# A change to a kernel

A Trainium2 kernel in raw Bass for eight cores. Each change is traced through the code before it is run; then its result is given, and at the end why.

## The inputs

From the reference program:

~~~python
kernel_name = 'mk_vit_tower_cls_d1_tok_img512_d41d87'
~~~

The reference program's inputs, by name, type and shape, before any split over the cores:

~~~text
x: float32 [16, 32, 32, 29]
cls_tok: float32 [1, 1, 512]
L0_tok_W: float32 [29, 512]
L0_attn_log_lambda: float32 [128]
L0_attn_B: float32 [128, 512]
L0_attn_C: float32 [512, 128]
L0_attn_log_dt: float32 []
L0_ffn_Wa: float32 [3, 160, 160]
L0_ffn_ba: float32 [3, 160]
L0_ffn_Ws: float32 [3, 160, 160]
L0_ffn_bs: float32 [3, 160]
~~~

## The kernel

This version passes the check below. Parts that the changes do not touch are left out, as marked.

~~~python
import math
from contextlib import ExitStack
import numpy as np
import concourse.bass as bass
from concourse import mybir
F32 = mybir.dt.float32
F32R = mybir.dt.float32r
BF16 = mybir.dt.bfloat16
I32 = mybir.dt.int32
ALU = mybir.AluOpType
ACT = mybir.ActivationFunctionType
AX = mybir.AxisListType
P = 128
CORES = 8
GROUP = 512
SLOTS = 80
SLOT_BASE = 1024.0
BLK = 32
NB = P // BLK
EPS = 1e-5
HALF = 0.5
OPC_ADD, ALU_LO, OP_START, NIB_A = 25, 16, 10, 0
IN_OP = OP_START + OPC_ADD
X_OP = 80 + OPC_ADD
FIELDS, NIB = 4, 16
RESULT = 100
OUT_LO, RES_END = 128, 192
DELTA = 2 * NIB + 1
NFEAT = 9
PIPE_ROWS = 2 * NFEAT
KF = 64
MAGIC = 1.5 * 2.0 ** 23
C_IDENT, C_TRI, C_NTRI, C_SLOT, C_NIBW, C_HOT, C_VAR, C_ROW, C_END = np.cumsum(
    [0, P, P, P, SLOTS, FIELDS * NIB, NIB, 8, 1]).tolist()
F_MAIN, F_MAIN_REM, F_REM_MAIN, F_REM, F_W3, F_B3, F_END = np.cumsum([0, 2 * P, 2 * BLK, 2 * P, P, 3 * BLK, 1]).tolist()
def position_table(seq_len, d_model):
    position = np.arange(seq_len, dtype=np.float32)[:, None]
    div_term = np.exp(np.arange(0, d_model, 2, dtype=np.float32) * (-math.log(10000.0) / d_model))
    pe = np.zeros((seq_len, d_model), dtype=np.float32)
    pe[:, 0::2] = np.sin(position * div_term)
    pe[:, 1::2] = np.cos(position * div_term)
    return pe
def constants(pe, batch):
    k = np.zeros((P, C_END), np.float32)
    i = np.arange(P)
    k[:, C_IDENT:C_TRI] = np.eye(P)
    k[:, C_TRI:C_NTRI] = i[:, None] <= i[None, :]
    k[:, C_NTRI:C_SLOT] = -(i[:, None] >= i[None, :]).astype(np.float32)
    k[:, C_SLOT:C_NIBW] = SLOT_BASE + np.arange(SLOTS)
    k[:, C_NIBW:C_HOT] = np.tile(NIB - np.arange(NIB), FIELDS)
    k[:, C_HOT:C_VAR] = np.arange(NIB)
    wide = pe.astype(np.float64)
    k[:, C_VAR:C_ROW] = wide.var(axis=1).reshape(8, P).T
    k[:, C_ROW] = i < batch
    return k
def after(eng, sem, count):
    if count > 0:
        eng.wait_ge(sem, count)
def vit_layer(nc, x_rep, x_nat, bw, lam, consts, peT_in, pe, wc, cls, ffn, wf, out):
    BATCH, D = out.shape[0], out.shape[2]
    TOK = out.shape[1] - 1
    NS = P
    F = x_nat.shape[1]
    GT = GROUP
    TPG = GT // P
    TILES = TOK // P
    G = BATCH * TOK // GT
    HALVES = TILES // TPG
    DC = D // P
    RG = NS + BLK
    WARM, WARM_MORE = 7, 3
    assert D == 512 and F <= BLK - 1 and TILES == 2 * TPG
    def tiles(g):
        return TPG + 1 if g == 1 else TPG
    def tile0(g):
        return TPG * ((g - 1) // BATCH)
    def h_index(g, c):
        return c if g == 1 else 1 + TPG * (g - 1) + c
# ... lines 79 to 82 left out
    PASSES = G + len(more)
    STORES = G + 3
    ctx = ExitStack()
    with ctx:
        def sb(name, shape, dt=F32):
            return ctx.enter_context(nc.sbuf_tensor(name, shape, dt))
        def sem(name):
            return ctx.enter_context(nc.semaphore(name))
        BW = sb("BW", [P, DC, RG])
        W4T = sb("W4T", [P, DC, NB, BLK])
        lam_sb = sb("lam_sb", [P, 2 + NS + TILES])
        t_col = lam_sb[:, 2 + NS:]
        log_decay = sb("log_decay", [P, 2 + NS])
        k_sb = sb("k_sb", [P, C_END])
        ident, tri = k_sb[:, C_IDENT:C_TRI], k_sb[:, C_TRI:C_NTRI]
        slot_no, hot = k_sb[:, C_SLOT:C_NIBW], k_sb[:, C_HOT:C_VAR]
        nib_w = k_sb[:, C_NIBW:C_HOT]
        var_pe = k_sb[:, C_VAR:C_ROW]
        row_mask = k_sb[:, C_ROW:C_END]
        ntri_bf = sb("ntri_bf", [P, P], BF16)
        ones_bf = sb("ones_bf", [P, P], BF16)
        mean_ones = sb("mean_ones", [P, P])
        ones5 = sb("ones5", [P, TPG + 1])
# ... lines 106 to 108 left out
        pe_u = sb("pe_u", [P, TILES, RG])
        wc_sb = sb("wc_sb", [P, 2 * D])
        W4, CT = wc_sb[:, 0:D], wc_sb[:, D:2 * D]
        w_x = sb("w_x", [P, D], F32R)
        w_mean = sb("w_mean", [P, BLK])
        r_x = sb("r_x", [P, RG], F32R)
        t_row = sb("t_row", [P, TOK])
        decayT = sb("decayT", [P, TOK])
        inv_decay = sb("inv_decay", [P, TILES, NS])
        cls_sb = sb("cls_sb", [P, D + DC])
        cls_st, cls_mv, cls_ve, cls_sd = (sb(n, [P, w]) for n, w in (("cls_st", 6), ("cls_mv", 2), ("cls_ve", 1), ("cls_sd", 1)))
        root_of_one = sb("root_of_one", [P, 1])
        cls_r = sb("cls_r", [P, 4])
        clsT = sb("clsT", [P, DC])
        carry_cls = sb("carry_cls", [P, 1])
# ... lines 124 to 134 left out
        xT = sb("xT", [P, G, GT], F32R)
        x_in = sb("x_in", [P, G, TPG, F])
        q_prod = sb("q_prod", [P, TPG, F])
        q_sum, ve1, sd1 = sb("q_sum", [P, TPG]), sb("ve1", [P, TPG]), sb("sd1", [P, TPG])
        rs1 = sb("rs1", [P, 4, TPG])
        state_in = sb("state_in", [P, 2, TPG, NS])
        carry = sb("carry", [P, G, TPG])
        stateT = sb("stateT", [P, 2, GT])
        ALL = 1 + TPG * G
        h1 = sb("h1", [P, ALL, D])
        o_sb = sb("o_sb", [P, ALL, D])
        h_sum, h_neg, h_sq = (sb(n, [P, ALL]) for n in ("h_sum", "h_neg", "h_sq"))
        ve2, sd2, thr = (sb(n, [P, TPG + 1]) for n in ("ve2", "sd2", "thr"))
# ... lines 148 to 152 left out
        marks, both = sb("marks", [P, TPG + 1, 3]), sb("both", [P, TPG + 1, 2])
# ... lines 154 to 173 left out
        bank = [ctx.enter_context(nc.psum_tensor(f"bank{n}", [P, 512], F32)) for n in range(8)]
        ps_scan = bank[2]
# ... lines 176 to 181 left out
        ld_peT = [sem(f"ld_peT{n}") for n in range(TILES // 2)]
        ld_pe = [sem(f"ld_pe{n}") for n in range(TILES // 2)]
        ld_xr = [sem(f"ld_xr{n}") for n in range(3)]
        ld_xn = [sem(f"ld_xn{n}") for n in range(3)]
        ones_ready, w_mean_ready, w_mean_sum, w_centred, r_ready, r_part, r_split = (
            sem(n) for n in ("ones_ready", "w_mean_ready", "w_mean_sum", "w_centred", "r_ready", "r_part", "r_split"))
        lam_exp, ld_step, clip_done, decay_exp, inv_ready, t_ready = (
            sem(n) for n in ("lam_exp", "ld_step", "clip_done", "decay_exp", "inv_ready", "t_ready"))
        cls_step, cls_root, clsT_ready, cls_state, cls_ready = (
            sem(n) for n in ("cls_step", "cls_root", "clsT_ready", "cls_state", "cls_ready"))
        pe_proj, pe_copied = sem("pe_proj"), sem("pe_copied")
        w_hi, w_split, wf_hi, wf_split, rows_zeroed, bf_ready = (
            sem(n) for n in ("w_hi", "w_split", "wf_hi", "wf_split", "rows_zeroed", "bf_ready"))
        first_hi, first_split, x_hi, x_split, u_ready, w_doubled = (
            sem(n) for n in ("first_hi", "first_split", "x_hi", "x_split", "u_ready", "w_doubled"))
        var_summed, var_shifted, ve1_ready, sd1_ready = (sem(n) for n in ("var_summed", "var_shifted", "ve1_ready", "sd1_ready"))
        root1 = [sem(f"root1_{n}") for n in range(4)]
        state_scaled, scan_ready, carry_ready, stateT_ready = (
            sem(n) for n in ("state_scaled", "scan_ready", "carry_ready", "stateT_ready"))
        h_ready, h_added, h_centre, h_squared, ve2_ready, sd2_ready, scale_done, o_scaled = (
            sem(n) for n in ("h_ready", "h_added", "h_centre", "h_squared", "ve2_ready", "sd2_ready", "scale_done", "o_scaled"))
        root2 = [sem(f"root2_{n}") for n in range(4)]
        thr_step, thr_ready, marks_done, row_masked, both_done, masks_done, active_done, sum_done = (
            sem(n) for n in ("thr_step", "thr_ready", "marks_done", "row_masked", "both_done", "masks_done", "active_done", "sum_done"))
        hits_done, max_done, nib_done, op_step, op_done, op_hi, op_split, feat_done, rows_ready = (
# ... lines 207 to 218 left out
        def u_tile(c):
            return bank[0][:, c * RG:(c + 1) * RG] if c < TPG - 1 else bank[1][:, 0:RG]
        def ps_pe(k):
            return bank[(3 if k < TPG else 5) + k % 2][:, 0:RG]
        def own(g):
            return slice(h_index(g, 0), h_index(g, 0) + tiles(g))
        def rows_of(g):
            first = 1 + P * tile0(g)
            return out[(g - 1) % BATCH, first:first + GT, :].rearrange("(c p) d -> p c d", p=P)
        @block.sync
        def _(sp):
            def load_x(part, groups):
                a, b = groups
                sp.dma_start(xr[:, a:b, :], x_rep[:, a * GT:b * GT].rearrange("p (g n) -> p g n", n=GT)
                             ).then_inc(ld_xr[part], 16)
                sp.dma_start(x_in[:, a:b, :, :],
                             x_nat[a * GT:b * GT, :].rearrange("(g c p) f -> p g c f", p=P, c=TPG)).then_inc(ld_xn[part], 16)
            def load_peT(n):
                sp.dma_start(peT[:, 2 * n:2 * n + 2, :, :], peT_in[:, 2 * n:2 * n + 2, :, :]).then_inc(ld_peT[n], 16)
            def load_pe(n):
                sp.dma_start(pe_sb[:, 2 * n:2 * n + 2, :],
                             pe[2 * P * n:2 * P * (n + 1), :].rearrange("(c p) d -> p c d", p=P)).then_inc(ld_pe[n], 16)
            sp.dma_start(lam_sb[:, :], lam).then_inc(ld_lam, 16)
            sp.dma_start(BW[:, :, :], bw).then_inc(ld_bw, 16)
            load_peT(0)
            sp.dma_start(xr[:, 0, :], x_rep[:, 0:GT]).then_inc(ld_xr[0], 16)
            load_peT(1)
            sp.dma_start(k_sb[:, :], consts).then_inc(ld_k, 16)
            sp.dma_start(x_in[:, 0, :, :], x_nat[0:GT, :].rearrange("(c p) f -> p c f", p=P)).then_inc(ld_xn[0], 16)
            sp.dma_start(cls_sb[:, :], cls).then_inc(ld_cls, 16)
            sp.dma_start(wc_sb[:, :], wc).then_inc(ld_wc, 16)
            load_pe(0)
            load_x(1, (1, 2))
            load_peT(2)
            load_pe(1)
            sp.dma_start(wf_sb[:, :, :], wf).then_inc(ld_wf, 16)
            load_peT(3)
            sp.dma_start(ffn_sb[:, :], ffn).then_inc(ld_ffn, 16)
            load_pe(2)
            load_pe(3)
            load_x(2, (2, G))
            for g in range(1, G):
                sp.wait_ge(o_done, g)
                sp.dma_start(rows_of(g), o_sb[:, h_index(g, 0):h_index(g, TPG), :]).then_inc(o_stored, 16)
                if g == 1:
                    sp.dma_start(out[:, 0, :], o_sb[0:BATCH, TPG, :]).then_inc(o_stored, 16)
            sp.wait_ge(o_scaled, G)
            mine = slice(h_index(G, 0), h_index(G, TPG))
            for cols in (slice(0, OUT_LO), slice(RES_END, D)):
                sp.dma_start(rows_of(G)[:, :, cols], o_sb[:, mine, cols]).then_inc(o_stored, 16)
            sp.wait_ge(o_done, G)
            sp.dma_start(rows_of(G)[:, :, OUT_LO:RES_END], o_sb[:, mine, OUT_LO:RES_END]).then_inc(o_stored, 16)
            sp.wait_ge(o_stored, 16 * STORES)
            sp.wait_ge(over_ready, 1)
            again = sp.value_load(over_flag[0:1, 0:1], min_val=0, max_val=1)
            with sp.If(again > 0):
                sp.wait_ge(o_done, PASSES)
                for g in range(1, G + 1):
                    sp.dma_start(rows_of(g)[:, :, OUT_LO:RES_END],
                                 o_sb[:, h_index(g, 0):h_index(g, TPG), OUT_LO:RES_END]).then_inc(o_restored, 16)
                sp.dma_start(out[:, 0, :], o_sb[0:BATCH, TPG, :]).then_inc(o_restored, 16)
                sp.wait_ge(o_restored, 16 * (G + 1))
            sp.nop()
        @block.gpsimd
        def _(pool):
            g_ = nc.gpsimd
            g_.iota(t_row[:, :], pattern=[[1, TOK]], base=1, channel_multiplier=0,
                    allow_small_or_imprecise_dtypes=True).then_inc(t_ready, 1)
            g_.memset(ones_bf[:, :], 1.0)
            pool.wait_ge(ld_bw, 16)
            g_.tensor_copy(BW2[:, :, 0:NS], BW[:, :, 0:NS])
            g_.tensor_scalar(BW2[:, :, NS:RG], BW[:, :, NS:RG], 2.0, None, ALU.mult).then_inc(w_doubled, 1)
            g_.memset(feat_rows[:, :, :].bitcast(F32), 0.0).then_inc(rows_zeroed, 1)
            pool.wait_ge(rows_zeroed, 1)
            def split_x(g):
                pool.wait_ge(ld_xr[min(g - 1, 2)], 16)
                g_.tensor_scalar(xT[:, g - 1, :], xr[:, g - 1, :], 1.0, None, ALU.mult).then_inc(x_hi, 1)
                pool.wait_ge(x_hi, g - 1)
                g_.tensor_tensor(xT[64:P, g - 1, :], xr[64:P, g - 1, :], xT[64:P, g - 1, :].bitcast(F32), ALU.subtract
                                 ).then_inc(x_split, 1)
                pool.wait_ge(x_split, g - 1)
            split_x(2)
            pool.wait_ge(ld_k, 16)
            g_.tensor_copy(ntri_bf[:, :], k_sb[:, C_NTRI:C_SLOT]).then_inc(bf_ready, 1)
            pool.wait_ge(bf_ready, 1)
            pool.wait_ge(wf_hi, 1)
            r = slice(BLK, KF)
            g_.tensor_tensor(w_feat[r, :, :], wf_sb[r, :, :], w_feat[r, :, :].bitcast(F32), ALU.subtract).then_inc(wf_split, 1)
            pool.wait_ge(wf_split, 1)
            for g in range(1, G + 1):
                if g + 2 <= G:
                    split_x(g + 2)
                nt, T, mine = tiles(g), slice(0, tiles(g)), own(g)
                pool.wait_ge(root2[3], g)
                g_.tensor_scalar(out_scale[:, mine], rs2[:, 3, T], 1.0, None, ALU.add)
                g_.tensor_tensor(out_bias[:, mine], h_neg[:, mine], rs2[:, 3, T], ALU.mult).then_inc(scale_done, 1)
                g_.tensor_tensor(op_c[:, T, :], h1[:, mine, X_OP:X_OP + 2], h_neg[:, mine].unsqueeze(2).to_broadcast([P, nt, 2]), ALU.add
                                 ).then_inc(op_step, 1)
                pool.wait_ge(op_step, g)
                g_.tensor_tensor(op_y[:, T, :], op_c[:, T, :], rs2[:, 3, T].unsqueeze(2).to_broadcast([P, nt, 2]), ALU.mult
                                 ).then_inc(op_done, 1)
                pool.wait_ge(op_done, g)
                after(pool, rows_ready, g - 1)
                g_.tensor_copy(feat[:, T, 4:8:2], op_y[:, T, :]).then_inc(op_hi, 1)
                pool.wait_ge(op_hi, g)
                g_.tensor_tensor(feat[:, T, 5:8:2], op_y[:, T, :], feat[:, T, 4:8:2].bitcast(F32), ALU.subtract).then_inc(op_split, 1)
                if g < G:
                    pool.wait_ge(slot_done, g)
                    after(pool, gather_ready, g - 2)
                    after(pool, selT_ready, g - 2)
                    for c in range(nt):
                        ins = g_.tensor_scalar(sel[:, g % 2, c, :], slot_no, slot_of[:, h_index(g, c):h_index(g, c) + 1], None, ALU.is_equal)
                    ins.then_inc(sel_ready, 1)
        @block.scalar
        def _(act):
            a = nc.scalar
            act.wait_ge(ld_lam, 16)
            a.activation(lam_sb[:, 0:2 + NS], lam_sb[:, 0:2 + NS], ACT.Exp).then_inc(lam_exp, 1)
            for n in range(HALVES):
                mine = slice(TPG * n, TPG * (n + 1))
                act.wait_ge(clip_done, 2 * n + 1)
                a.activation(inv_decay[:, mine, :], inv_decay[:, mine, :], ACT.Exp, scale=-1.0).then_inc(decay_exp, 1)
                act.wait_ge(clip_done, 2 * n + 2)
                a.activation(decayT[:, GT * n:GT * (n + 1)], decayT[:, GT * n:GT * (n + 1)], ACT.Exp).then_inc(decay_exp, 1)
                if n == 0:
                    act.wait_ge(ld_xr[0], 16)
                    a.copy(xT[:, 0, :], xr[:, 0, :]).then_inc(first_hi, 1)
            def copy_pe(k):
                act.wait_ge(pe_proj, k + 1)
                a.copy(pe_u[:, k, :], ps_pe(k)).then_inc(pe_copied, 1)
            def sqrt1(g):
                act.wait_ge(ve1_ready, g)
                a.activation(sd1[:, :], ve1[:, :], ACT.Sqrt).then_inc(sd1_ready, 1)
            def sqrt2(g):
                act.wait_ge(ve2_ready, g)
                a.activation(sd2[:, 0:tiles(g)], ve2[:, 0:tiles(g)], ACT.Sqrt).then_inc(sd2_ready, 1)
            def square(g, c):
                i = h_index(g, c)
                act.wait_ge(h_added, i + 1)
                a.activation(o_sb[:, i, :], h1[:, i, :], ACT.Square, bias=h_sum[:, i:i + 1], scale=-float(D), accum_out=h_sq[:, i:i + 1]
                             ).then_inc(h_squared, 1)
# ... lines 360 to 374 left out
            def hidden1(n):
                act.wait_ge(l1_ready, n)
                a.activation(hid1[:, 0:4, :], ps_hid, ACT.Relu).then_inc(relu1, 1)
                act.wait_ge(l1_rem_ready, n)
                a.activation(hid1[:, 4, :], ps_c[:, 0:SLOTS], ACT.Relu).then_inc(relu1_rem, 1)
            def copy_selT(n):
                act.wait_ge(selT_ready, n)
                after(act, spread_ready, n - 1)
                a.copy(selT[:, 0:TPG, :], ps_sel[0:SLOTS, :].rearrange("p (c t) -> p c t", t=P)).then_inc(selT_copied, 1)
            def hidden2(n):
                act.wait_ge(l2_ready, n)
                after(act, y3_parts, n - 1)
                a.activation(hid2[:, :, :], ps_hid[:, 0:3, :], ACT.Relu).then_inc(relu2, 1)
            def bias_y3(n):
                act.wait_ge(ld_ffn, 16)
                act.wait_ge(y3_parts, n)
                after(act, y3_ready, n - 1)
                a.activation(y3[:, :], ps_c[0:3 * BLK, 0:SLOTS], ACT.Identity, bias=b3).then_inc(y3_biased, 1)
# ... lines 393 to 460 left out
        def _(dve):
            v = nc.vector
            v.memset(mean_ones[:, :], 1.0 / D).then_inc(ones_ready, 1)
            v.memset(ones5[:, :], 1.0)
            v.memset(feat[:, :, NFEAT - 1:NFEAT].bitcast(F32), 1.0)
            dve.wait_ge(lam_exp, 1)
            v.tensor_scalar(log_decay[:, :], lam_sb[:, 0:2 + NS], lam_sb[:, 1:2], -1.0, ALU.mult, ALU.mult).then_inc(ld_step, 1)
            dve.wait_ge(ld_step, 1)
            v.tensor_scalar(log_decay[:, :], log_decay[:, :], 0.0, None, ALU.min).then_inc(ld_step, 1)
            def clip(n):
                for c in range(TPG * n, TPG * (n + 1)):
                    ins = v.tensor_scalar(inv_decay[:, c, :], log_decay[:, 2:2 + NS], t_col[:, c:c + 1], -30.0, ALU.mult, ALU.max)
                ins.then_inc(clip_done, 1)
            def clip_turned(n):
                cols = slice(GT * n, GT * (n + 1))
                v.tensor_scalar(decayT[:, cols], t_row[:, cols], log_decay[:, 0:1], -30.0, ALU.mult, ALU.max
                                ).then_inc(clip_done, 1)
            dve.wait_ge(ld_step, 2)
            clip(0)
            dve.wait_ge(w_mean_ready, 1)
            v.reduce_sum(w_mean[:, :], bank[6][:, 0:DC * BLK].rearrange("p (c f) -> p f c", c=DC), axis=AX.X).then_inc(w_mean_sum, 1)
            dve.wait_ge(w_mean_sum, 1)
            v.tensor_tensor(W4T[:, :, :, :], BW[:, :, NS:RG].unsqueeze(2).to_broadcast([P, DC, NB, BLK]),
                            w_mean[:, :].unsqueeze(1).unsqueeze(1).to_broadcast([P, DC, NB, BLK]), ALU.subtract
                            ).then_inc(w_centred, 1)
            dve.wait_ge(t_ready, 1)
            clip_turned(0)
            clip(1)
            clip_turned(1)
            dve.wait_ge(first_hi, 1)
            v.tensor_tensor(xT[64:P, 0, :], xr[64:P, 0, :], xT[64:P, 0, :].bitcast(F32), ALU.subtract).then_inc(first_split, 1)
            dve.wait_ge(decay_exp, 1)
            v.tensor_scalar(inv_decay[:, 0:TPG, :], inv_decay[:, 0:TPG, :], 1e6, None, ALU.min).then_inc(inv_ready, 1)
            dve.wait_ge(r_ready, 1)
            v.tensor_copy(r_x[:, :], bank[5][:, 0:RG]).then_inc(r_part, 1)
            dve.wait_ge(r_part, 1)
            for r in (slice(BLK, 2 * BLK), slice(3 * BLK, P)):
                v.tensor_tensor(r_x[r, :], bank[5][r, 0:RG], r_x[r, :].bitcast(F32), ALU.subtract).then_inc(r_split, 1)
            dve.wait_ge(decay_exp, 3)
            v.tensor_scalar(inv_decay[:, TPG:TILES, :], inv_decay[:, TPG:TILES, :], 1e6, None, ALU.min).then_inc(inv_ready, 1)
            def cls_mean():
                dve.wait_ge(ld_cls, 16)
                v.bn_stats(cls_st[:, :], cls_sb[:, 0:D]).then_inc(cls_step, 1)
                dve.wait_ge(cls_step, 1)
                v.bn_aggr(cls_mv[:, :], cls_st[:, :]).then_inc(cls_step, 1)
                dve.wait_ge(cls_step, 2)
                v.tensor_scalar(clsT[:, :], cls_sb[:, D:D + DC], cls_mv[:, 0:1], None, ALU.subtract).then_inc(clsT_ready, 1)
                v.tensor_scalar(cls_ve[:, :], cls_mv[:, 1:2], EPS, None, ALU.add).then_inc(cls_step, 1)
            def cls_norm(k):
                if k == 0:
                    dve.wait_ge(cls_root, 1)
                    v.reciprocal(cls_r[:, 0:1], cls_sd[:, :]).then_inc(cls_step, 1)
                elif k == 1:
                    dve.wait_ge(cls_step, 4)
                    v.tensor_tensor(cls_r[:, 1:2], cls_r[:, 0:1], cls_r[:, 0:1], ALU.mult).then_inc(cls_step, 1)
                elif k == 2:
                    dve.wait_ge(cls_step, 5)
                    v.scalar_tensor_tensor(cls_r[:, 2:3], cls_r[:, 1:2], -0.5, cls_ve[:, :], ALU.mult, ALU.mult).then_inc(cls_step, 1)
                else:
                    dve.wait_ge(cls_step, 6)
                    v.scalar_tensor_tensor(cls_r[:, 3:4], cls_r[:, 2:3], 1.5, cls_r[:, 0:1], ALU.add, ALU.mult).then_inc(cls_step, 1)
            def cls_carry():
                dve.wait_ge(cls_step, 7)
                dve.wait_ge(cls_state, 1)
                v.tensor_tensor(carry_cls[:, :], bank[7][:, 0:1], cls_r[:, 3:4], ALU.mult).then_inc(cls_step, 1)
                dve.wait_ge(cls_step, 8)
                v.tensor_copy(stateT_cls[:, :], carry_cls[:, 0:1].to_broadcast([P, P])).then_inc(cls_ready, 1)
            def u_var(g):
                dve.wait_ge(u_ready, g)
                dve.wait_ge(ld_xn[min(g - 1, 2)], 16)
                for c in range(TPG):
                    ins = v.scalar_tensor_tensor(q_prod[:, c, :], u_tile(c)[:, NS:NS + F], 1.0 / D, x_in[:, g - 1, c, :],
                                                 ALU.mult, ALU.mult, accum_out=q_sum[:, c:c + 1])
                ins.then_inc(var_summed, 1)
            def u_var_pe(g):
                t0 = tile0(g)
                dve.wait_ge(var_summed, g)
                v.tensor_tensor(ve1[:, :], q_sum[:, :], var_pe[:, t0:t0 + TPG], ALU.add).then_inc(var_shifted, 1)
            def u_var_eps(g):
                dve.wait_ge(var_shifted, g)
                v.tensor_scalar(ve1[:, :], ve1[:, :], 0.0, EPS, ALU.max, ALU.add).then_inc(ve1_ready, 1)
            def newton(k, sems, n, t, sd, ve, nt):
                if k:
# ... lines 544 to 553 left out
            def newton1(k, g):
                if k == 0:
                    dve.wait_ge(sd1_ready, g)
                newton(k, root1, g, rs1, sd1[:, :], ve1[:, :], TPG)
            def newton2(k, g):
                nt = tiles(g)
                if k == 0:
                    dve.wait_ge(sd2_ready, g)
                    after(dve, op_done, g - 1)
                newton(k, root2, g, rs2, sd2[:, 0:nt], ve2[:, 0:nt], nt)
            def u_scale(g, c):
                if c == 0:
                    dve.wait_ge(root1[3], g)
                    after(dve, scan_ready, TPG * (g - 2))
                ins = v.scalar_tensor_tensor(state_in[:, g % 2, c, :], u_tile(c)[:, 0:NS], rs1[:, 3, c:c + 1],
                                             inv_decay[:, tile0(g) + c, :], ALU.mult, ALU.mult)
                ins.then_inc(state_scaled, 1)
            def carry_on(g):
                dve.wait_ge(scan_ready, TPG * g)
                if tile0(g):
                    dve.wait_ge(carry_ready, g - BATCH)
                v.tensor_tensor_scan(carry[:, g - 1, :], ones5[:, 0:TPG], ps_scan[:, P - 1:GT:P], before(g, 0), ALU.mult, ALU.add
                                     ).then_inc(carry_ready, 1)
            def before(g, c):
                if c:
                    return carry[:, g - 1, c - 1:c]
                return carry[:, g - 1 - BATCH, TPG - 1:TPG] if tile0(g) else carry_cls[:, 0:1]
            def turn_state(g, c):
                if c == 0:
                    after(dve, h_ready, h_index(g - 2, tiles(g - 2)) if g > 2 else 0)
                dve.wait_ge(scan_ready, TPG * g)
                if c or tile0(g):
                    dve.wait_ge(carry_ready, g if c else g - BATCH)
                first = (tile0(g) + c) * P
                v.scalar_tensor_tensor(stateT[:, g % 2, c * P:(c + 1) * P], ps_scan[:, c * P:(c + 1) * P], before(g, c),
                                       decayT[:, first:first + P], ALU.add, ALU.mult).then_inc(stateT_ready, 1)
            def h_add(g, c):
                i = h_index(g, c)
                dve.wait_ge(h_ready, i + 1)
                base = pe_sb[:, tile0(g) + c, :] if c < TPG else cls_sb[:, 0:D]
                if c < TPG:
                    dve.wait_ge(ld_pe[(tile0(g) + c) // 2], 16)
                v.scalar_tensor_tensor(h1[:, i, :], ps_h[i % 2][:, :], 1.0, base, ALU.mult, ALU.add,
                                       accum_out=h_sum[:, i:i + 1]).then_inc(h_added, 1)
            def h_eps(g):
                dve.wait_ge(h_squared, h_index(g, tiles(g) - 1) + 1)
                v.tensor_scalar(ve2[:, 0:tiles(g)], h_sq[:, own(g)], 1.0 / D ** 3, EPS, ALU.mult, ALU.add).then_inc(ve2_ready, 1)
                v.tensor_scalar(h_neg[:, own(g)], h_sum[:, own(g)], -1.0 / D, None, ALU.mult).then_inc(h_centre, 1)
            def h_norm(g):
                T, mine = slice(0, tiles(g)), own(g)
                dve.wait_ge(root2[3], g)
                dve.wait_ge(h_centre, g)
                v.scalar_tensor_tensor(thr[:, T], ve2[:, T], HALF, rs2[:, 3, T], ALU.mult, ALU.mult).then_inc(thr_step, 1)
                dve.wait_ge(thr_step, g)
                v.tensor_tensor(thr[:, T], thr[:, T], h_neg[:, mine], ALU.subtract).then_inc(thr_ready, 1)
            def mark_active(g):
                nt, T, mine = tiles(g), slice(0, tiles(g)), own(g)
                dve.wait_ge(thr_ready, g)
                v.tensor_tensor(marks[:, T, :], h1[:, mine, 0:3], thr[:, T].unsqueeze(2).to_broadcast([P, nt, 3]), ALU.is_gt
                                ).then_inc(marks_done, 1)
                for c in range(nt):
                    ins = v.scalar_tensor_tensor(first_hit[:, c, :], h1[:, h_index(g, c), ALU_LO:ALU_LO + FIELDS * NIB],
                                                 thr[:, c:c + 1], nib_w, ALU.is_gt, ALU.mult)
                    if c == 0:
                        dve.wait_ge(marks_done, g)
                        if nt > TPG:
                            v.tensor_tensor(marks[:, TPG, :], marks[:, TPG, :], row_mask.to_broadcast([P, 3]), ALU.mult
                                            ).then_inc(row_masked, 1)
                            dve.wait_ge(row_masked, 1)
                        v.tensor_tensor(both[:, T, :], marks[:, T, 1:3], marks[:, T, 0:1].to_broadcast([P, nt, 2]), ALU.mult
                                        ).then_inc(both_done, 1)
                    elif c == 1:
                        dve.wait_ge(both_done, g)
                        v.tensor_copy(masks[:, mine, 0], both[:, T, 0])
                        v.tensor_tensor(masks[:, mine, 1], both[:, T, 1], both[:, T, 0], ALU.is_gt).then_inc(masks_done, 1)
                    elif c == 2:
                        dve.wait_ge(masks_done, g)
                        after(dve, slots_ready, g - 1)
                        v.tensor_tensor(active[:, T], masks[:, mine, 0].bitcast(F32), masks[:, mine, 1].bitcast(F32), ALU.add
                                        ).then_inc(active_done, 1)
                ins.then_inc(hits_done, 1)
                dve.wait_ge(active_done, g)
                v.tensor_tensor_scan(active_sum[:, T], ones5[:, T], active[:, T], 0.0, ALU.mult, ALU.add).then_inc(sum_done, 1)
            def features(g, k):
                nt, T, mine = tiles(g), slice(0, tiles(g)), own(g)
                if k == 0:
                    dve.wait_ge(hits_done, g)
                    v.reduce_max(hit_max[:, T, :], first_hit[:, T, :].rearrange("p c (f k) -> p c f k", f=FIELDS), axis=AX.X
                                 ).then_inc(max_done, 1)
                elif k == 1:
                    dve.wait_ge(max_done, g)
                    v.tensor_scalar(hit_pos[:, T, :], hit_max[:, T, :], -1.0, float(NIB), ALU.mult, ALU.add).then_inc(nib_done, 1)
                elif k == 2:
                    dve.wait_ge(nib_done, g)
                    v.scalar_tensor_tensor(feat[:, T, 0:4], hit_max[:, T, :], 0.0, hit_pos[:, T, :], ALU.is_gt, ALU.mult
                                           ).then_inc(feat_done, 1)
                else:
                    dve.wait_ge(feat_done, g)
                    dve.wait_ge(op_split, g)
                    dve.wait_ge(rows_zeroed, 1)
                    for m in range(2):
                        ins = v.tensor_tensor(
                            feat_rows[:, mine, 0:KF].rearrange("p c (d f) -> p c d f", d=2)[:, :, :, NFEAT * m:NFEAT * (m + 1)],
                            feat[:, T, :].bitcast(F32).unsqueeze(2).to_broadcast([P, nt, 2, NFEAT]),
                            masks[:, mine, m:m + 1].bitcast(F32).unsqueeze(3).to_broadcast([P, nt, 2, NFEAT]), ALU.mult)
                    ins.then_inc(rows_ready, 1)
            def number_slots(g):
                nt, T = tiles(g), slice(0, tiles(g))
                dve.wait_ge(slots_ready, g)
                v.scalar_tensor_tensor(slot_of[:, own(g)], active[:, T], SLOT_BASE, ps_sel[:, 0:nt], ALU.mult, ALU.add
                                       ).then_inc(slot_done, 1)
                v.tensor_scalar(over[:, g - 1:g], ps_sel[:, 8:9], float(SLOTS), None, ALU.is_gt).then_inc(over_step, 1)
            def select(n, c, slots, nt):
                if c == 0:
# ... lines 668 to 673 left out
            def result(n, k):
# ... lines 675 to 683 left out
                elif k == 2:
                    dve.wait_ge(res_done, n)
                    v.tensor_scalar(res_up[:, :], res[:, 0:2], 0.0, MAGIC, ALU.max, ALU.add).then_inc(res_rounded, 1)
                elif k == 3:
                    dve.wait_ge(res_rounded, n)
                    v.tensor_scalar(res_int[:, :], res_up[:, :], -MAGIC, float(NIB - 1), ALU.add, ALU.min).then_inc(res_back, 1)
                    after(dve, spread_ready, n - 1)
                    v.tensor_scalar(delta[:, 2 * NIB:DELTA], res[:, 2:3], HALF, HALF, ALU.is_gt, ALU.mult)
                else:
                    dve.wait_ge(res_back, n)
                    v.tensor_tensor(delta[:, 0:2 * NIB].rearrange("p (o k) -> p o k", o=2),
                                    hot[0:SLOTS, :].unsqueeze(1).to_broadcast([SLOTS, 2, NIB]),
                                    res_int[:, :].unsqueeze(2).to_broadcast([SLOTS, 2, NIB]), ALU.is_equal).then_inc(delta_ready, 1)
            def add_result(n, g):
                nt = tiles(g)
                dve.wait_ge(spread_ready, n)
                dve.wait_ge(o_scaled, g)
                cols = o_sb[:, own(g), OUT_LO:OUT_LO + DELTA]
                v.scalar_tensor_tensor(cols, ps_c[:, 0:nt * DELTA].rearrange("p (c k) -> p c k", k=DELTA), 2.0, cols,
                                       ALU.mult, ALU.add).then_inc(o_done, 1)
            cls_mean()
            dve.wait_ge(ld_wc, 16)
# ... lines 706 to 710 left out
            u_var(1)
            u_var_pe(1)
            u_var_eps(1)
            for k in range(4):
                newton1(k, 1)
                cls_norm(k)
            dve.wait_ge(inv_ready, 1)
            u_scale(1, 0)
            cls_carry()
            for c in range(1, TPG):
                u_scale(1, c)
            dve.wait_ge(decay_exp, 4)
            dve.wait_ge(inv_ready, 2)
            turn_state(1, 0)
            carry_on(1)
            for c in range(1, TPG):
                turn_state(1, c)
            h_add(1, 0)
            h_add(1, 1)
            u_var(2)
            u_var_pe(2)
            u_var_eps(2)
            for s in range(G + 1):
                g, e = s + 1, s + 2
                if s == 0:
# ... lines 736 to 740 left out
                    newton1(3, e)
                    u_scale(e, 0)
                    u_scale(e, 1)
                    u_scale(e, 2)
                    u_scale(e, 3)
                    h_add(g, TPG)
                    carry_on(e)
                    turn_state(e, 0)
                    turn_state(e, 1)
                    turn_state(e, 2)
                    h_eps(g)
                    turn_state(e, 3)
                    newton2(0, g)
                    newton2(1, g)
                    newton2(2, g)
                    newton2(3, g)
                    h_norm(g)
                    mark_active(g)
# ... lines 759 to 768 left out
                elif s < G - 1:
# ... lines 770 to 773 left out
                    newton1(3, e)
                    u_scale(e, 0)
                    u_scale(e, 1)
                    u_scale(e, 2)
                    u_scale(e, 3)
                    h_add(g, 3)
                    carry_on(e)
                    turn_state(e, 0)
                    turn_state(e, 1)
                    h_eps(g)
                    turn_state(e, 2)
                    newton2(0, g)
                    newton2(1, g)
                    newton2(2, g)
                    newton2(3, g)
                    h_norm(g)
                    turn_state(e, 3)
                    mark_active(g)
                    h_add(e, 0)
                    features(g, 0)
                    if e < G:
                        u_var(e + 1)
                    result(s, 0)
# ... lines 797 to 861 left out
        def _(pe_):
# ... lines 863 to 866 left out
            pe_.wait_ge(ld_bw, 16)
            t.matmul(bank[6][:, 0:DC * BLK], mean_ones[:, :], BW[:, :, NS:RG], start=True, stop=True).then_inc(w_mean_ready, 1)
            for _ in range(WARM_MORE):
                t.matmul(bank[7][:, 0:P], mean_ones[:, :], mean_ones[:, :], start=True, stop=True)
# ... lines 871 to 878 left out
            def embed(g, c):
                if c == 0:
# ... lines 881 to 884 left out
                    else:
                        pe_.wait_ge(x_split, g - 1)
                        pe_.wait_ge(state_scaled, TPG * (g - 1))
                pe_.wait_ge(pe_copied, tile0(g) + c + 1)
                t.matmul(u_tile(c), ident, pe_u[:, tile0(g) + c, :], start=True, stop=False)
                ins = t.matmul(u_tile(c), xT[:, g - 1, c * P:(c + 1) * P], r_x[:, :], start=False, stop=True)
                if c == TPG - 1:
                    ins.then_inc(u_ready, 1)
            def scan(g):
                after(pe_, stateT_ready, TPG * (g - 1))
                for c in range(TPG):
                    pe_.wait_ge(state_scaled, TPG * (g - 1) + c + 1)
                    t.matmul(ps_scan[:, c * P:(c + 1) * P], state_in[:, g % 2, c, :], tri, start=True, stop=True).then_inc(scan_ready, 1)
            def hidden(g, c):
                i = h_index(g, c)
                if c < TPG:
                    pe_.wait_ge(stateT_ready, TPG * (g - 1) + c + 1)
                after(pe_, h_added, i - 1)
                if c < TPG:
                    t.matmul(ps_h[i % 2][:, :], xT[:, g - 1, c * P:(c + 1) * P], w_x[:, :], start=True, stop=False)
                    t.matmul(ps_h[i % 2][:, :], stateT[:, g % 2, c * P:(c + 1) * P], CT, start=False, stop=True
                             ).then_inc(h_ready, 1)
                else:
                    pe_.wait_ge(cls_ready, 1)
                    t.matmul(ps_h[i % 2][:, :], stateT_cls[:, :], CT, start=True, stop=True).then_inc(h_ready, 1)
            def keep_busy(n):
                pe_.wait_ge(h_added, h_index(G, TPG) - 1)
                for _ in range(n):
                    t.matmul(ps_h[h_index(G, TPG) % 2][:, :], xT[:, G - 1, 0:P], w_x[:, :], start=True, stop=True)
            def count(g):
# ... lines 915 to 919 left out
                t.matmul(ps_sel[:, 0:nt], ones_bf[:, :], active_sum[:, 0:nt], start=False, stop=True)
                t.matmul(ps_sel[:, 8:9], ones_bf[:, :], active_sum[:, nt - 1:nt], start=True, stop=True).then_inc(slots_ready, 1)
            def gather(n, g):
                nt = tiles(g)
# ... lines 924 to 935 left out
            def turn_selection(n, g):
                after(pe_, selT_copied, n - 1)
                for c in range(TPG):
                    ins = t.transpose(ps_sel[0:SLOTS, c * P:(c + 1) * P], sel[:, n % 2, c, :].bitcast(F32), ident)
                ins.then_inc(selT_ready, 1)
# ... lines 941 to 964 left out
            def layer3(n):
                pe_.wait_ge(relu2, n)
                for k in range(3):
                    ins = t.matmul(ps_c[BLK * k:BLK * (k + 1), 0:SLOTS], w3[:, k, :], hid2[:, k, :], start=True, stop=True)
                ins.then_inc(y3_parts, 1)
            def turn_result(n):
                pe_.wait_ge(y3_biased, n)
                t.transpose(ps_c[0:SLOTS, 0:3 * BLK], y3[:, :], ident[0:3 * BLK, 0:3 * BLK]).then_inc(y3_ready, 1)
# ... lines 973 to 1103 left out
    for first, part in ((F_MAIN, main), (F_MAIN_REM, main_rem), (F_REM_MAIN, rem_main), (F_REM, rem), (F_W3, w3)):
        w[:, first:first + part[0].size] = part.reshape(P, -1)
    return w, wf.reshape(2 * BLK, 8, P)
def kernel(x, cls_tok, L0_tok_W, L0_attn_log_lambda, L0_attn_B, L0_attn_C, L0_attn_log_dt,
# ... lines 1108 to 1114 left out
    W, B, C = np.asarray(L0_tok_W), np.asarray(L0_attn_B), np.asarray(L0_attn_C)
    cls_row = np.asarray(cls_tok).reshape(-1)
    D, NS = W.shape[1], B.shape[0]
    DC = D // P
    def chunks(a):
        return a.T.reshape(DC, P, -1).transpose(1, 0, 2)
# ... lines 1121 to 1130 left out
    shared = {
# ... lines 1132 to 1136 left out
        "wc": np.concatenate([np.tile(W_pad, (NB, 1)), C.T], axis=1),
        "cls": np.concatenate([np.tile(cls_row[None, :], (P, 1)), cls_row.reshape(DC, P).T], axis=1),
# ... lines 1139 to 1143 left out
    for c in range(CORES):
# ... lines 1145 to 1148 left out
        maps.append(dict(x_rep=np.tile(x_pad, (NB, 1)), x_nat=x_nat, **shared))
    names = ("x_rep", "x_nat", "bw", "lam", "consts", "peT", "pe", "wc", "cls", "ffn", "wf")
    args = [nc.dram_tensor(f"in_{n}", maps[0][n].shape, F32, kind="ExternalInput").ap() for n in names]
    out = nc.dram_tensor("out", (share, tok + 1, D), F32, kind="ExternalOutput").ap()
# ... lines 1153 to 1156 left out
~~~

## The check

Each version is built for the chip and then run in the instruction-level simulator with its race detector on. The run must end, and the outputs must be finite and agree with the reference within bounds. A version can fail by a data race, a semaphore race, a deadlock, NaN or inf, wrong values, a read of memory that it has not written, or a refusal by the build. The simulator fills memory that was never written with NaN and refuses most reads of bytes that still belong to an earlier tile.

## Change 1, to the kernel above

~~~diff
--- before.py
+++ after.py
@@ -30,8 +30,8 @@
 PIPE_ROWS = 2 * NFEAT
 KF = 64
 MAGIC = 1.5 * 2.0 ** 23
-C_IDENT, C_TRI, C_NTRI, C_SLOT, C_NIBW, C_HOT, C_VAR, C_ROW, C_END = np.cumsum(
-    [0, P, P, P, SLOTS, FIELDS * NIB, NIB, 8, 1]).tolist()
+C_IDENT, C_NTRI, C_SLOT, C_NIBW, C_HOT, C_VAR, C_ROW, C_END = np.cumsum(
+    [0, P, P, SLOTS, FIELDS * NIB, NIB, 8, 1]).tolist()
 F_MAIN, F_MAIN_REM, F_REM_MAIN, F_REM, F_W3, F_B3, F_END = np.cumsum([0, 2 * P, 2 * BLK, 2 * P, P, 3 * BLK, 1]).tolist()
 def position_table(seq_len, d_model):
     position = np.arange(seq_len, dtype=np.float32)[:, None]
@@ -43,8 +43,7 @@
 def constants(pe, batch):
     k = np.zeros((P, C_END), np.float32)
     i = np.arange(P)
-    k[:, C_IDENT:C_TRI] = np.eye(P)
-    k[:, C_TRI:C_NTRI] = i[:, None] <= i[None, :]
+    k[:, C_IDENT:C_NTRI] = np.eye(P)
     k[:, C_NTRI:C_SLOT] = -(i[:, None] >= i[None, :]).astype(np.float32)
     k[:, C_SLOT:C_NIBW] = SLOT_BASE + np.arange(SLOTS)
     k[:, C_NIBW:C_HOT] = np.tile(NIB - np.arange(NIB), FIELDS)
@@ -94,7 +93,7 @@
         t_col = lam_sb[:, 2 + NS:]
         log_decay = sb("log_decay", [P, 2 + NS])
         k_sb = sb("k_sb", [P, C_END])
-        ident, tri = k_sb[:, C_IDENT:C_TRI], k_sb[:, C_TRI:C_NTRI]
+        ident = k_sb[:, C_IDENT:C_NTRI]
         slot_no, hot = k_sb[:, C_SLOT:C_NIBW], k_sb[:, C_HOT:C_VAR]
         nib_w = k_sb[:, C_NIBW:C_HOT]
         var_pe = k_sb[:, C_VAR:C_ROW]
@@ -112,9 +111,10 @@
         w_x = sb("w_x", [P, D], F32R)
         w_mean = sb("w_mean", [P, BLK])
         r_x = sb("r_x", [P, RG], F32R)
+        rate = sb("rate", [P, 1])
         t_row = sb("t_row", [P, TOK])
-        decayT = sb("decayT", [P, TOK])
-        inv_decay = sb("inv_decay", [P, TILES, NS])
+        ratio = sb("ratio", [P, TOK])
+        weight = sb("weight", [P, TILES, NS])
         cls_sb = sb("cls_sb", [P, D + DC])
         cls_st, cls_mv, cls_ve, cls_sd = (sb(n, [P, w]) for n, w in (("cls_st", 6), ("cls_mv", 2), ("cls_ve", 1), ("cls_sd", 1)))
         root_of_one = sb("root_of_one", [P, 1])
@@ -138,7 +138,6 @@
         q_sum, ve1, sd1 = sb("q_sum", [P, TPG]), sb("ve1", [P, TPG]), sb("sd1", [P, TPG])
         rs1 = sb("rs1", [P, 4, TPG])
         state_in = sb("state_in", [P, 2, TPG, NS])
-        carry = sb("carry", [P, G, TPG])
         stateT = sb("stateT", [P, 2, GT])
         ALL = 1 + TPG * G
         h1 = sb("h1", [P, ALL, D])
@@ -185,8 +184,8 @@
         ld_xn = [sem(f"ld_xn{n}") for n in range(3)]
         ones_ready, w_mean_ready, w_mean_sum, w_centred, r_ready, r_part, r_split = (
             sem(n) for n in ("ones_ready", "w_mean_ready", "w_mean_sum", "w_centred", "r_ready", "r_part", "r_split"))
-        lam_exp, ld_step, clip_done, decay_exp, inv_ready, t_ready = (
-            sem(n) for n in ("lam_exp", "ld_step", "clip_done", "decay_exp", "inv_ready", "t_ready"))
+        lam_exp, ld_step, clip_done, decay_exp, weight_ready, t_ready, room_left = (
+            sem(n) for n in ("lam_exp", "ld_step", "clip_done", "decay_exp", "weight_ready", "t_ready", "room_left"))
         cls_step, cls_root, clsT_ready, cls_state, cls_ready = (
             sem(n) for n in ("cls_step", "cls_root", "clsT_ready", "cls_state", "cls_ready"))
         pe_proj, pe_copied = sem("pe_proj"), sem("pe_copied")
@@ -196,8 +195,7 @@
             sem(n) for n in ("first_hi", "first_split", "x_hi", "x_split", "u_ready", "w_doubled"))
         var_summed, var_shifted, ve1_ready, sd1_ready = (sem(n) for n in ("var_summed", "var_shifted", "ve1_ready", "sd1_ready"))
         root1 = [sem(f"root1_{n}") for n in range(4)]
-        state_scaled, scan_ready, carry_ready, stateT_ready = (
-            sem(n) for n in ("state_scaled", "scan_ready", "carry_ready", "stateT_ready"))
+        state_scaled, state_turned, stateT_ready = (sem(n) for n in ("state_scaled", "state_turned", "stateT_ready"))
         h_ready, h_added, h_centre, h_squared, ve2_ready, sd2_ready, scale_done, o_scaled = (
             sem(n) for n in ("h_ready", "h_added", "h_centre", "h_squared", "ve2_ready", "sd2_ready", "scale_done", "o_scaled"))
         root2 = [sem(f"root2_{n}") for n in range(4)]
@@ -282,7 +280,7 @@
         @block.gpsimd
         def _(pool):
             g_ = nc.gpsimd
-            g_.iota(t_row[:, :], pattern=[[1, TOK]], base=1, channel_multiplier=0,
+            g_.iota(t_row[:, :], pattern=[[1, TOK]], base=0, channel_multiplier=0,
                     allow_small_or_imprecise_dtypes=True).then_inc(t_ready, 1)
             g_.memset(ones_bf[:, :], 1.0)
             pool.wait_ge(ld_bw, 16)
@@ -337,9 +335,9 @@
             for n in range(HALVES):
                 mine = slice(TPG * n, TPG * (n + 1))
                 act.wait_ge(clip_done, 2 * n + 1)
-                a.activation(inv_decay[:, mine, :], inv_decay[:, mine, :], ACT.Exp, scale=-1.0).then_inc(decay_exp, 1)
+                a.activation(weight[:, mine, :], weight[:, mine, :], ACT.Exp).then_inc(decay_exp, 1)
                 act.wait_ge(clip_done, 2 * n + 2)
-                a.activation(decayT[:, GT * n:GT * (n + 1)], decayT[:, GT * n:GT * (n + 1)], ACT.Exp).then_inc(decay_exp, 1)
+                a.activation(ratio[:, GT * n:GT * (n + 1)], ratio[:, GT * n:GT * (n + 1)], ACT.Exp, scale=-1.0).then_inc(decay_exp, 1)
                 if n == 0:
                     act.wait_ge(ld_xr[0], 16)
                     a.copy(xT[:, 0, :], xr[:, 0, :]).then_inc(first_hi, 1)
@@ -465,17 +463,19 @@
             v.memset(feat[:, :, NFEAT - 1:NFEAT].bitcast(F32), 1.0)
             dve.wait_ge(lam_exp, 1)
             v.tensor_scalar(log_decay[:, :], lam_sb[:, 0:2 + NS], lam_sb[:, 1:2], -1.0, ALU.mult, ALU.mult).then_inc(ld_step, 1)
-            dve.wait_ge(ld_step, 1)
+            v.tensor_scalar(rate[:, :], lam_sb[:, 0:1], lam_sb[:, 1:2], 0.0, ALU.mult, ALU.max).then_inc(ld_step, 1)
+            dve.wait_ge(ld_step, 2)
             v.tensor_scalar(log_decay[:, :], log_decay[:, :], 0.0, None, ALU.min).then_inc(ld_step, 1)
             def clip(n):
                 for c in range(TPG * n, TPG * (n + 1)):
-                    ins = v.tensor_scalar(inv_decay[:, c, :], log_decay[:, 2:2 + NS], t_col[:, c:c + 1], -30.0, ALU.mult, ALU.max)
+                    ins = v.tensor_scalar(weight[:, c, :], log_decay[:, 2:2 + NS], t_col[:, c:c + 1], -30.0, ALU.mult, ALU.max)
                 ins.then_inc(clip_done, 1)
             def clip_turned(n):
                 cols = slice(GT * n, GT * (n + 1))
-                v.tensor_scalar(decayT[:, cols], t_row[:, cols], log_decay[:, 0:1], -30.0, ALU.mult, ALU.max
-                                ).then_inc(clip_done, 1)
-            dve.wait_ge(ld_step, 2)
+                v.tensor_scalar(ratio[:, cols], t_row[:, cols], log_decay[:, 0:1], 30.0, ALU.mult, ALU.add).then_inc(room_left, 1)
+                dve.wait_ge(room_left, n + 1)
+                v.tensor_scalar(ratio[:, cols], ratio[:, cols], rate[:, 0:1], 0.0, ALU.min, ALU.max).then_inc(clip_done, 1)
+            dve.wait_ge(ld_step, 3)
             clip(0)
             dve.wait_ge(w_mean_ready, 1)
             v.reduce_sum(w_mean[:, :], bank[6][:, 0:DC * BLK].rearrange("p (c f) -> p f c", c=DC), axis=AX.X).then_inc(w_mean_sum, 1)
@@ -490,14 +490,14 @@
             dve.wait_ge(first_hi, 1)
             v.tensor_tensor(xT[64:P, 0, :], xr[64:P, 0, :], xT[64:P, 0, :].bitcast(F32), ALU.subtract).then_inc(first_split, 1)
             dve.wait_ge(decay_exp, 1)
-            v.tensor_scalar(inv_decay[:, 0:TPG, :], inv_decay[:, 0:TPG, :], 1e6, None, ALU.min).then_inc(inv_ready, 1)
+            v.tensor_scalar(weight[:, 0:TPG, :], weight[:, 0:TPG, :], 1e6, 1.0, ALU.mult, ALU.min).then_inc(weight_ready, 1)
             dve.wait_ge(r_ready, 1)
             v.tensor_copy(r_x[:, :], bank[5][:, 0:RG]).then_inc(r_part, 1)
             dve.wait_ge(r_part, 1)
             for r in (slice(BLK, 2 * BLK), slice(3 * BLK, P)):
                 v.tensor_tensor(r_x[r, :], bank[5][r, 0:RG], r_x[r, :].bitcast(F32), ALU.subtract).then_inc(r_split, 1)
             dve.wait_ge(decay_exp, 3)
-            v.tensor_scalar(inv_decay[:, TPG:TILES, :], inv_decay[:, TPG:TILES, :], 1e6, None, ALU.min).then_inc(inv_ready, 1)
+            v.tensor_scalar(weight[:, TPG:TILES, :], weight[:, TPG:TILES, :], 1e6, 1.0, ALU.mult, ALU.min).then_inc(weight_ready, 1)
             def cls_mean():
                 dve.wait_ge(ld_cls, 16)
                 v.bn_stats(cls_st[:, :], cls_sb[:, 0:D]).then_inc(cls_step, 1)
@@ -564,29 +564,26 @@
             def u_scale(g, c):
                 if c == 0:
                     dve.wait_ge(root1[3], g)
-                    after(dve, scan_ready, TPG * (g - 2))
+                    after(dve, state_turned, TPG * (g - 2))
                 ins = v.scalar_tensor_tensor(state_in[:, g % 2, c, :], u_tile(c)[:, 0:NS], rs1[:, 3, c:c + 1],
-                                             inv_decay[:, tile0(g) + c, :], ALU.mult, ALU.mult)
+                                             weight[:, tile0(g) + c, :], ALU.mult, ALU.mult)
                 ins.then_inc(state_scaled, 1)
-            def carry_on(g):
-                dve.wait_ge(scan_ready, TPG * g)
-                if tile0(g):
-                    dve.wait_ge(carry_ready, g - BATCH)
-                v.tensor_tensor_scan(carry[:, g - 1, :], ones5[:, 0:TPG], ps_scan[:, P - 1:GT:P], before(g, 0), ALU.mult, ALU.add
-                                     ).then_inc(carry_ready, 1)
-            def before(g, c):
-                if c:
-                    return carry[:, g - 1, c - 1:c]
-                return carry[:, g - 1 - BATCH, TPG - 1:TPG] if tile0(g) else carry_cls[:, 0:1]
-            def turn_state(g, c):
-                if c == 0:
+            def recur(g, part):
+                cols = slice(part * GT // 2, (part + 1) * GT // 2)
+                first = tile0(g) * P
+                dve.wait_ge(state_turned, TPG * g)
+                if part:
+                    dve.wait_ge(stateT_ready, 2 * g - 1)
+                    start = stateT[:, g % 2, GT // 2 - 1:GT // 2]
+                elif tile0(g):
+                    dve.wait_ge(stateT_ready, 2 * (g - BATCH))
+                    start = stateT[:, g % 2, GT - 1:GT]
+                else:
+                    start = carry_cls[:, 0:1]
+                if part == 0:
                     after(dve, h_ready, h_index(g - 2, tiles(g - 2)) if g > 2 else 0)
-                dve.wait_ge(scan_ready, TPG * g)
-                if c or tile0(g):
-                    dve.wait_ge(carry_ready, g if c else g - BATCH)
-                first = (tile0(g) + c) * P
-                v.scalar_tensor_tensor(stateT[:, g % 2, c * P:(c + 1) * P], ps_scan[:, c * P:(c + 1) * P], before(g, c),
-                                       decayT[:, first:first + P], ALU.add, ALU.mult).then_inc(stateT_ready, 1)
+                v.tensor_tensor_scan(stateT[:, g % 2, cols], ratio[:, first + cols.start:first + cols.stop], ps_scan[:, cols],
+                                     start, ALU.mult, ALU.add).then_inc(stateT_ready, 1)
             def h_add(g, c):
                 i = h_index(g, c)
                 dve.wait_ge(h_ready, i + 1)
@@ -714,17 +711,16 @@
             for k in range(4):
                 newton1(k, 1)
                 cls_norm(k)
-            dve.wait_ge(inv_ready, 1)
+            dve.wait_ge(weight_ready, 1)
             u_scale(1, 0)
             cls_carry()
             for c in range(1, TPG):
                 u_scale(1, c)
             dve.wait_ge(decay_exp, 4)
-            dve.wait_ge(inv_ready, 2)
-            turn_state(1, 0)
-            carry_on(1)
-            for c in range(1, TPG):
-                turn_state(1, c)
+            dve.wait_ge(weight_ready, 2)
+            dve.wait_ge(cls_ready, 1)
+            recur(1, 0)
+            recur(1, 1)
             h_add(1, 0)
             h_add(1, 1)
             u_var(2)
@@ -744,12 +740,9 @@
                     u_scale(e, 2)
                     u_scale(e, 3)
                     h_add(g, TPG)
-                    carry_on(e)
-                    turn_state(e, 0)
-                    turn_state(e, 1)
-                    turn_state(e, 2)
+                    recur(e, 0)
                     h_eps(g)
-                    turn_state(e, 3)
+                    recur(e, 1)
                     newton2(0, g)
                     newton2(1, g)
                     newton2(2, g)
@@ -777,17 +770,14 @@
                     u_scale(e, 2)
                     u_scale(e, 3)
                     h_add(g, 3)
-                    carry_on(e)
-                    turn_state(e, 0)
-                    turn_state(e, 1)
+                    recur(e, 0)
                     h_eps(g)
-                    turn_state(e, 2)
                     newton2(0, g)
                     newton2(1, g)
                     newton2(2, g)
                     newton2(3, g)
+                    recur(e, 1)
                     h_norm(g)
-                    turn_state(e, 3)
                     mark_active(g)
                     h_add(e, 0)
                     features(g, 0)
@@ -891,14 +881,14 @@
                 if c == TPG - 1:
                     ins.then_inc(u_ready, 1)
             def scan(g):
-                after(pe_, stateT_ready, TPG * (g - 1))
+                after(pe_, stateT_ready, 2 * (g - 1))
                 for c in range(TPG):
                     pe_.wait_ge(state_scaled, TPG * (g - 1) + c + 1)
-                    t.matmul(ps_scan[:, c * P:(c + 1) * P], state_in[:, g % 2, c, :], tri, start=True, stop=True).then_inc(scan_ready, 1)
+                    t.transpose(ps_scan[:, c * P:(c + 1) * P], state_in[:, g % 2, c, :], ident).then_inc(state_turned, 1)
             def hidden(g, c):
                 i = h_index(g, c)
                 if c < TPG:
-                    pe_.wait_ge(stateT_ready, TPG * (g - 1) + c + 1)
+                    pe_.wait_ge(stateT_ready, 2 * (g - 1) + 2 * c // TPG + 1)
                 after(pe_, h_added, i - 1)
                 if c < TPG:
                     t.matmul(ps_h[i % 2][:, :], xT[:, g - 1, c * P:(c + 1) * P], w_x[:, :], start=True, stop=False)
~~~

### Trace

1. Hunks in order.
 - Constants: `C_TRI` goes; `k_sb` loses 128 columns; `tri` goes.
 - Buffers: `rate` [P,1] is new, `decayT` becomes `ratio`, `inv_decay` becomes `weight`, `carry` goes.
 - Semaphores: `inv_ready` becomes `weight_ready`; `room_left` is new; `scan_ready` and `carry_ready` become `state_turned`.
 - GpSimd: the iota into `t_row` starts at 0.
 - ScalarE: Exp on `weight` without the negative scale, on `ratio` with it.
 - VectorE setup: `rate`, `ld_step` counts, a two-step `clip_turned`, and the `weight` clamp.
 - `u_scale` waits on `state_turned`; `carry_on`, `before` and `turn_state` become `recur` with two halves.
 - VectorE schedule: `recur` calls replace the old ones in three places.
 - TensorE: `scan` transposes instead of multiplying by `tri`; `hidden` has new counts.

2. Is the algebra the same? Before, state_t = d_t·(carry + Σ u_s·inv_s), with d_t = exp(max(ld·t, -30)) and inv_s = min(1/d_s, 1e6). The recurrence needs state_t = (d_t/d_{t-1})·state_{t-1} + d_t·inv_t·u_t. The last weight is min(1, 1e6·d_t), which is Exp followed by `1e6, 1.0, ALU.mult, ALU.min`. The ratio's negative logarithm is the smaller of the rate and the room left above -30, floored at 0. With `base=0`, column j holds t-1, so `30 + ld·(t-1)` is that room. `min(rate)`, `max(0)` and Exp with `scale=-1.0` give the ratio. At t=1 it is exp(-rate), applied to `carry_cls`, which matches d_1·carry. Past the clip it is 1. The algebra agrees.

3. `rate` is `lam_sb[:, 0:1]` times `lam_sb[:, 1:2]`, floored at 0: the negative of `log_decay[:, 0:1]` after its `min`. Both inputs are behind `lam_exp`. `ld_step` reaches 1, then 2; the in-place `min` waits for 2 and `clip(0)` for 3. The second step of `clip_turned` waits `room_left` n+1, so its read of the first step's write is ordered. These links close.

4. VectorE issues `clip(0)`, `clip_turned(0)`, `clip(1)`, `clip_turned(1)`, giving `clip_done` 1 to 4; the new first step increments only `room_left`. ScalarE waits 1, 2, 3, 4 in that order and raises `decay_exp` to 4. `weight` is clamped behind 1 and 3, and `recur(1, 0)` sits behind `decay_exp` 4 and `weight_ready` 2. Thus `ratio` is complete before its first read. The old name `decayT` is absent from all printed new lines.

5. The scan operands: `ratio` in SBUF, `ps_scan[:, cols]` in PSUM, 256 columns each, output in `stateT`, start a [P,1] SBUF column. The Trainium skill's PSUM page allows one PSUM tensor input per VectorE instruction, and there is one. The removed scan had the same operand memories and operations: `ones5` multiplied the state and PSUM was added. The start for half 1 is column 255 and the output begins at 256, with `stateT_ready` 2g-1 awaited. All start partitions are 0.

6. Which state does the second image half start from? `start = stateT[:, g % 2, GT - 1:GT]` must still hold group g-BATCH, but `stateT` has two slots and slot g%2 was last written by group g-2. So BATCH must be 2; otherwise another image's state is taken, or one from the wrong group. BATCH is `share`, set in left-out lines. TOK is 1024 from `TILES == 2 * TPG`, so G = 2·BATCH.
 BATCH 1 gives G = 2, and `load_x(2, (2, G))` would be an empty transfer. BATCH 4 gives ALL = 33: `h1` and `o_sb` take 135,168 bytes per partition. `peT`, `pe_sb`, `xr` and `xT`, at the shapes their loads imply, add about 65,536 for 200,704; `BW`, `BW2`, `pe_u`, `wc_sb`, `t_row`, `decayT`, `inv_decay`, `state_in` and `stateT` add over 34,000 more. That exceeds the usable SBUF, about 208 KiB. BATCH 2 remains: `x` has 16 images over eight cores. The line that sets `share` is left out.

7. With BATCH 2, G = 4. `recur(3, 0)` waits `stateT_ready` 2, reads slot 1 column 511 of group 1, and writes columns 0 to 255. Column 511 is overwritten only by `recur(3, 1)`, which waits for 5, after the first half. `recur(4, 0)` waits 4 and reads slot 0 of group 2. Groups 1 and 2 start at `carry_cls`, behind `cls_ready`.

8. Overwriting `stateT` while TensorE reads it: `recur(3, 0)` waits `h_ready` 5, all five tiles of group 1; `recur(4, 0)` waits 9. Half 1 follows on the same in-order queue. Ordered.

9. `hidden` waits `2 * (g - 1) + 2 * c // TPG + 1`, evaluated left to right as (2c)//4: c = 0, 1 give +1 and c = 2, 3 give +2. Tiles 0 and 1 occupy columns 0 to 255, the first half. For g = 4 the counts are 7 and 8, and eight increments exist.

10. `scan(g)` waits `2 * (g - 1)`, so both recurrences of g-1 have left bank 2 before the next transpose writes it. `recur` waits `state_turned` 4g, all four transposes. So neither a PSUM overlap nor a collision on the shown accesses. `u_scale(g, 0)` waits 4(g-2), after TensorE read the same `state_in` slot. Lines naming the other bank 2 users, if any, are left out.

11. The transpose takes fp32 `state_in` [128,128] and fp32 `ident` into fp32 PSUM, like `turn_selection`. State index lands on partitions and time on columns, which `ratio` and `log_decay[:, 0:1]` assume; the triangular product had that orientation too. `embed` used `ident` earlier, so its load is already awaited. Four transposes in one bank only clear bits, not data.

12. Does moving half 1 behind `newton2` make a cycle? `hidden(e, 2)` now needs it, but also waits `h_added` through tile (e, 0), and `h_add(e, 0)` is issued after `mark_active(g)`. TensorE therefore already stood there until after `newton2(·, g)`. `h_eps(g)` needs only tiles of g, whose `h_add` precedes it. For s = 0, half 1 sits where tile 3 sat. `scan(e)` needs `stateT_ready` 2g, met one trip earlier. No cycle shows. The TensorE order in left-out lines is not guessed.

13. Left-out lines might use `tri`, `t_row` or a removed name; the printed readers of each are all converted. Semaphore count is unchanged: one added, one net removed. Space shrinks.

14. Accuracy: a ratio error repeats over steps, but the decay forgets it. The old sum of large `inv_decay` terms was no more exact. The feature thresholds use the same path as before.

15. The riskiest access is the start column in slot g%2, correct when BATCH is 2, which the space and the loads nearly force; `dve.wait_ge(stateT_ready, 2 * (g - BATCH))` orders it. The remaining exposure is an unseen reader. The forecast is a pass.

Verdict before the run: it passes the check (chance of passing: 85 in 100).

### Result

The version passed the check. It also gave the right result on a Trainium2 chip.

## Why change 1 passed

A near version failed with a data race:

~~~text
PsumBankConflict: PSUM bank conflict (core 0): DVE READ(bank2) and the earlier PE WRITE(bank2) both use PSUM bank 2, partitions 0-31, and nothing orders them: the earlier instruction is PE instruction #54 and engine DVE is only synchronized with PE instructions through #53.
Prior Instruction I-2062 :  PE Matmult wait:S[state_scaled]>=3 out=[dt.float32@bank2_set+256:[[512, 128], [1, 128]]] in=[dt.float32@k_sb_set:[[425, 128], [1, 128]], dt.float32@state_in_set+768:[[1024, 128], [1, 128]]] start_tensor_calc=True stop_tensor_calc=True is_transpose=True tile_size=(128, 128) tile_position=(0, 0)  update:S[state_turned]++1
[cut]
~~~

From that version to this one:

~~~diff
--- before.py
+++ after.py
@@ -572,5 +572,5 @@
                 cols = slice(part * GT // 2, (part + 1) * GT // 2)
                 first = tile0(g) * P
-                dve.wait_ge(state_turned, TPG * (g - 1) + (part + 1) * TPG // 2)
+                dve.wait_ge(state_turned, TPG * g)
                 if part:
                     dve.wait_ge(stateT_ready, 2 * g - 1)
~~~

The easiest place to break is `recur(g, 0)`. It reads only columns 0 to 255 of `ps_scan`, but the four transposes of `scan(g)` all write bank 2. The line `dve.wait_ge(state_turned, TPG * g)` makes VectorE wait for all four. In the kernel before the change, `dve.wait_ge(scan_ready, TPG * g)` in `carry_on` and `turn_state` did this.

The near version waited for `TPG * (g - 1) + (part + 1) * TPG // 2`, which is 2 for g = 1, part 0. The named PE instruction is a transpose that waits `state_scaled` 3 and writes `bank2_set+256`: the third tile, outside the columns being read. The reader is known only as a DVE read of bank 2, synchronized through PE #53 and not #54; it is likely `recur(1, 0)`.

The deciding rule is in the message and in the Trainium skill's PSUM page: two engines on one bank and quadrant must be ordered, even at disjoint columns. In the other direction, `after(pe_, stateT_ready, 2 * (g - 1))` keeps the next transposes off bank 2 until both halves are read. On a chip, by that page, the near version would risk a collision error and wrong reads (not run).

The trace in hindsight. The forecast was right. Step 10 decided it: `state_turned` 4g, all four transposes, before any read of bank 2. Step 8 and step 9 recount: 5 and 9 for `h_ready`, 7 and 8 for `hidden`. 

Step 6 took BATCH 2 from the 16 images over eight cores; the line that sets `share` is left out. The pass supports BATCH 2, since with BATCH 3 slot g%2 would hold another group's state. Step 14 was a guess on accuracy; the result shows only that the error is within the check's bounds. Steps 12 and 13 left the hidden TensorE order and unseen readers open; the pass closes both for this check, and the chip run gave the right result.

To carry over. When a change splits a PSUM read into column halves while TensorE writes the bank in several tiles, check that each half is ordered against every write to that bank and quadrant, not only against those of the tiles it reads.
